# A change to a kernel

A Trainium2 kernel in raw Bass. Each change is traced through the code before it is run; then its result is given, and at the end why.

## The inputs

From the reference program:

~~~python
kernel_name = 'mk_xattn_ffn_d1_seqx_r4_3efd0d'
~~~

The reference program's inputs, by name, type and shape:

~~~text
x: float32 [8, 256, 256]
ctx_1024: float32 [8, 120, 256]
L0_xattn_Wq: float32 [256, 1024]
L0_xattn_bq: float32 [1024]
L0_xattn_Wk: float32 [256, 1024]
L0_xattn_bk: float32 [1024]
L0_xattn_Wv: float32 [256, 1024]
L0_xattn_bv: float32 [1024]
L0_xattn_Wo: float32 [1024, 256]
L0_xattn_bo: float32 [256]
L0_ffn_clip_x: float32 [1]
L0_ffn_clip_down: float32 [1]
L0_ffn_w_gate: float32 [704, 256]
L0_ffn_w_up: float32 [704, 256]
L0_ffn_w_down: float32 [256, 704]
~~~

## The kernel

This version passes the check below. Parts that the changes do not touch are left out, as marked.

~~~python
from contextlib import ExitStack
import concourse.bass as bass
from concourse import mybir
P = 128
B, SQ, DM = 8, 256, 256
SK = 120
H, D = 16, 64
I = 704
KT = DM // P
PAIRS = B // 2
SLOTS = H // 2
QT = SQ // P
TP = 2 * QT
PT = TP * P
NT = B * QT
IT = (I + P - 1) // P
ILAST = I - (IT - 1) * P
CH = NT // TP
WSCALE = 8.0
# ... lines 20 to 23 left out
EPS = 1e-5
WCHUNKS = 4
WC = H * D // WCHUNKS
OUT_LAG = 5
HALF = SLOTS // 2
def build(nc, x, ctx_in, Wq, bq, Wk, bk, Wv, bv, Wo, bo, clip_x, clip_down, w_gate, w_up, w_down, out):
    f32, f16, bf16 = mybir.dt.float32, mybir.dt.float16, mybir.dt.bfloat16
    ALU, ACT, X = mybir.AluOpType, mybir.ActivationFunctionType, mybir.AxisListType.X
    ds = bass.ds
    with ExitStack() as stack:
        def sem(name):
            return stack.enter_context(nc.semaphore(name))
        def sb(name, shape, dt, scope=stack):
            return scope.enter_context(nc.sbuf_tensor(name, shape, dt))
        x_sb = sb("x_sb", [P, NT, DM], f32)
# ... lines 39 to 43 left out
        minus_half = sb("minus_half", [P, NT], f32)
# ... lines 45 to 48 left out
        bo_row = sb("bo_row", [1, DM], f32)
        bo_all = sb("bo_all", [P, DM], f32)
        clips = sb("clips", [1, 2], f32)
        clip_exp = sb("clip_exp", [1, 2], f32)
        clip_scale = sb("clip_scale", [1, 2], f32)
        wg_f = sb("wg_f", [P, IT, DM], f32)
        wu_f = sb("wu_f", [P, IT, DM], f32)
        wd_f = sb("wd_f", [P, KT, IT * P], f32)
        wgT = sb("wgT", [P, KT, IT * P], bf16)
        wuT = sb("wuT", [P, KT, IT * P], bf16)
        wdT = sb("wdT", [P, IT, DM], bf16)
        xstats = sb("xstats", [P, NT, 6], f32)
        xmv = sb("xmv", [P, NT, 2], f32)
        xveps = sb("xveps", [P, NT], f32)
        xrstd = sb("xrstd", [P, NT], f32)
        stats = sb("stats", [P, TP, 6], f32)
# ... lines 65 to 71 stand in the diff
        wd_scale_all = sb("wd_scale_all", [P, DM], f32)
        attn = ExitStack()
        ctx_sb = sb("ctx_sb", [SK, 2, DM], f32, attn)
        W16 = {n: [sb(f"{n}_{part}", [P, KT, H * D], f16, attn) for part in ("hi", "lo")] for n in ("Wq", "Wk", "Wv")}
        Wo_f = sb("Wo_f", [P, SLOTS, DM], f32, attn)
        Wo16 = [sb(f"Wo_{part}", [P, SLOTS, DM], f16, attn) for part in ("hi", "lo")]
# ... lines 78 to 91 left out
        oT = [sb(f"oT_{part}", [P, SLOTS, PT], f16, attn) for part in ("hi", "lo")]
        stage = ExitStack()
        Wstage = {n: sb(f"{n}_stage", [P, KT, H * D], f32, stage) for n in ("Wq", "Wk", "Wv")}
        stage.close()
        late = ExitStack()
        xh2 = sb("xh2", [P, NT, DM], f32, late)
        w_int = {n: sb(f"{n}_int", [P, IT * DM], bf16, late) for n in ("gate", "up", "down")}
        late.close()
        attn.close()
# ... lines 101 to 107 stand in the diff
        xq = sb("xq", [P, NT, DM], bf16, ffn)
        xqT = sb("xqT", [P, KT, NT * P], bf16, ffn)
        sil = sb("sil", [P, 2, PT], f32, ffn)
        h = sb("h", [P, CH, IT, PT], f32, ffn)
        hq = sb("hq", [P, CH, IT, PT], bf16, ffn)
        y = sb("y", [P, NT, DM], f32, ffn)
        ffn.close()
        banks = [stack.enter_context(nc.psum_tensor(f"bank{n}", [P, 512], f32)) for n in range(8)]
        S_bank = banks[0:2]
        T_bank = [banks[n][:, :].bitcast(f16) for n in (2, 3)]
        PV_bank = banks[4:6]
# ... lines 119 to 125 stand in the diff
        w_scaled, w_hi, wq_lo, wkv_lo, wo_hi, wo_lo = sem("w_scaled"), sem("w_hi"), sem("wq_lo"), sem("wkv_lo"), sem("wo_hi"), sem("wo_lo")
        bias_cols, bias_scaled, clip_exp_done, bv_wide_done, bo_psum, bo_done = sem("bias_cols"), sem("bias_scaled"), sem("clip_exp_done"), sem("bv_wide_done"), sem("bo_psum"), sem("bo_done")
        bn_done, stats_done, rstd_done, ln_done, xb_done = (
            sem("bn_done"), sem("stats_done"), sem("rstd_done"), sem("ln_done"), sem("xb_done"))
        pool_chain, dve_chain = sem("pool_chain"), sem("dve_chain")
# ... lines 131 to 137 stand in the diff
        s_done = [sem("s_done0"), sem("s_done1")]
        max_done = [sem("max_done0"), sem("max_done1")]
        bias_done = [sem("bias_done0"), sem("bias_done1")]
        exp_done = [sem("exp_done0"), sem("exp_done1")]
        split_hi = [sem("split_hi0"), sem("split_hi1")]
        split_lo = [sem("split_lo0"), sem("split_lo1")]
        t_done = [sem("t_done0"), sem("t_done1")]
        pT_done = [sem("pT_done0"), sem("pT_done1")]
        pv_done = [sem("pv_done0"), sem("pv_done1")]
        rden_done = [sem("rden_done0"), sem("rden_done1")]
        o_done = [sem("o_done0"), sem("o_done1")]
        ot_done, ot_hi, ot_lo = sem("ot_done"), sem("ot_hi"), sem("ot_lo")
        out_done, out_added = sem("out_done"), sem("out_added")
        pad_done, wint_done, wT_psum, wT_done = sem("pad_done"), sem("wint_done"), sem("wT_psum"), sem("wT_done")
        diag_done, wds_psum, wds_done = sem("diag_done"), sem("wds_psum"), sem("wds_done")
        veps_done, peak_done = sem("veps_done"), sem("peak_done")
        peak_psum, prow_done, scale_psum, scale_done = sem("peak_psum"), sem("prow_done"), sem("scale_psum"), sem("scale_done")
        gscale_done = sem("gscale_done")
        xr_done, xq_done, xqT_psum, xqT_done = sem("xr_done"), sem("xq_done"), sem("xqT_psum"), sem("xqT_done")
        gate_done, up_done, sil_done, h_done, hr_done, hc_done, hq_done = (
            sem("gate_done"), sem("up_done"), sem("sil_done"), sem("h_done"), sem("hr_done"), sem("hc_done"), sem("hq_done"))
        down_done, y_done, res_done = sem("down_done"), sem("y_done"), sem("res_done")
        block = stack.enter_context(nc.Block())
        def exists(it, j, d):
            return not (is_first(it) and j + d < 0) and not (
                isinstance(it, int) and it == PAIRS - 1 and j + d >= SLOTS)
        def slot_no(it, j, d):
            return it * SLOTS + (j + d)
        def first(it, j, d, n=1):
            return is_first(it) and j + d < n
        def out_tile(it, j):
            n = j - OUT_LAG
            return it * SLOTS + n, n // SLOTS, n % TP, (n % SLOTS) // TP
        def has_out(it, j):
# ... lines 172 to 181 stand in the diff
        def is_last(it):
            return isinstance(it, int) and it == PAIRS - 1
        def is_first(it):
            return isinstance(it, int) and it == 0
        def finishes(it, j):
            _, off, t, half = out_tile(it, j)
# ... lines 188 to 199 left out
        def tile_of(tensor, row):
            return tensor[:, ds(row, 1), :].rearrange("p a d -> p (a d)")
        def n_q(it, j):
            return slot_no(it, j, 2) + 1
        def int_view(name):
            if name == "down":
                return w_int[name][:, :].rearrange("p (t n) -> p t n", t=KT)[:, :, 0:I]
# ... lines 207 to 212 stand in the diff
        def _(sp):
            x_v = x.rearrange("b (t p) d -> p (b t) d", p=P)
            sp.dma_start(x_sb[:, 0:TP, :], x_v[:, 0:TP, :]).then_inc(x_in[0], 16)
            ctx_v = ctx_in.rearrange("b k d -> k b d")
            sp.dma_start(ctx_sb[:, :, :], ctx_v[:, 0:2, :]).then_inc(ctx_in_s, 16)
            views = [(n, a.rearrange("(t p) n -> p t n", p=P)) for n, a in (("Wq", Wq), ("Wk", Wk), ("Wv", Wv))]
            for c in range(WCHUNKS):
                for n, a in views:
                    sp.dma_start(Wstage[n][:, :, c * WC:(c + 1) * WC], a[:, :, c * WC:(c + 1) * WC]).then_inc(w_in[c], 16)
                if c == 0:
                    sp.dma_start(x_sb[:, TP:2 * TP, :], x_v[:, TP:2 * TP, :]).then_inc(x_in[1], 16)
                    sp.dma_start(Wo_f[:, :, :], Wo.rearrange("(j p) n -> p j n", p=P)).then_inc(wo_in, 16)
# ... lines 225 to 240 left out
        def _(pool):
            count = [0]
            def link(ins):
                count[0] += 1
                ins.then_inc(pool_chain, 1)
                pool.wait_ge(pool_chain, count[0])
# ... lines 247 to 249 left out
            link(nc.gpsimd.memset(mask[:, :, :], 0.0))
            nc.gpsimd.affine_select(out=mask[:, :, :], in_=mask[:, :, :], compare_op=ALU.is_ge, fill=MASKED, base=0,
                                    pattern=[[0, 2], [-1, SK]], channel_multiplier=1).then_inc(ident_done, 1)
# ... lines 253 to 258 stand in the diff
                nc.gpsimd.tensor_tensor(xrstd[:, tiles], xveps[:, tiles], minus_half[:, tiles], ALU.pow).then_inc(rstd_done, 1)
            def second_rstd(pair):
                pool.wait_ge(mv_done, pair + 1)
                pool.sem_inc(pool_waited, 1)
                nc.gpsimd.tensor_scalar(veps[:, :], mv[:, :, 1], EPS, None, ALU.add).then_inc(veps_done, 1)
                pool.wait_ge(veps_done, pair + 1)
                nc.gpsimd.tensor_tensor(rstd[:, :], veps[:, :], minus_half[:, 0:TP], ALU.pow).then_inc(pool_rstd, 1)
            def add_bias(pair):
                pool.wait_ge(bo_done, 1)
                pool.wait_ge(ln_done, pair + 1)
                xs = x_sb[:, ds(pair * TP, TP), :]
                nc.gpsimd.tensor_tensor(xs, xs, bo_all[:, :].unsqueeze(1).broadcast_to((P, TP, DM)),
# ... lines 271 to 285 stand in the diff
                    if first(it, j, 1):
                        pool.wait_ge(consts_done, 5)
                    for hd in range(2):
# ... lines 289 to 291 left out
                        nc.gpsimd.tensor_tensor(prob16[:, ring, hd, 0], prob[:, ring, hd],
                                                ones[:, 0:SK].unsqueeze(1).broadcast_to((P, 4, SK)),
                                                ALU.mult).then_inc(split_hi[hd], 1)
                        pool.wait_ge(split_hi[hd], n + 1)
                        nc.gpsimd.tensor_tensor(prob16[:, ring, hd, 1], prob[:, ring, hd], prob16[:, ring, hd, 0],
                                                ALU.subtract).then_inc(split_lo[hd], 1)
# ... lines 298 to 300 left out
                if is_first(it) and j in W_STEPS:
                    weights_low(W_STEPS[j])
                if is_first(it) and j == 3:
                    add_bias(0)
                if has_next_pair(it) and j == 4:
# ... lines 306 to 320 stand in the diff
                nc.gpsimd.tensor_tensor(ys, ys, x_sb[:, 2 * n:2 * n + 2, :], ALU.add).then_inc(res_done, 1)
        @block.scalar
        def _(act):
            def aux(n, what, pair, bank=X_bank):
                act.wait_ge(aux_done, n + 1)
                if what > 0:
                    nc.scalar.activation(xT[0][:, what - 1, ds(pair * PT, PT)], bank[:, :], ACT.Copy).then_inc(aux_hi, 1)
                else:
                    nc.scalar.activation(cT[0][:, :, ds(pair * 2 * SK, 2 * SK)], bank[:, 0:KT * 2 * SK].rearrange("p (t n) -> p t n", t=KT),
                                         ACT.Copy).then_inc(aux_hi, 1)
# ... lines 331 to 343 stand in the diff
                aux(what, what, 0, banks[2 + what])
            def exps(it, j, hd):
                n, ring = slot_no(it, j, 1), (j + 1) % 2
# ... lines 347 to 353 left out
            def step(it, j):
                if exists(it, j, 2):
                    n, ring, slot = slot_no(it, j, 2), j % 2, (j + 2) % SLOTS
# ... lines 357 to 373 left out
                if exists(it, j, 0):
                    act.wait_ge(t_done[1], slot_no(it, j, 0) + 1)
                    nc.scalar.activation(probT[:, 1], T_bank[1][0:SK, :].rearrange("p (a u c) -> p a u c", a=2, u=4),
                                         ACT.Copy).then_inc(pT_done[1], 1)
                if exists(it, j, 1):
                    exps(it, j, 1)
                if exists(it, j, 2):
                    act.wait_ge(q_done, n_q(it, j))
                    nc.scalar.activation(q[0][:, j % 2, :], A_bank[:, :], ACT.Identity,
                                         bias=bq_sb[:, (j + 2) % SLOTS:(j + 2) % SLOTS + 1]).then_inc(q_hi, 1)
                if has_next_pair(it) and j in AUX_STEPS:
                    aux((it + 1) * 3 + AUX_STEPS[j], AUX_STEPS[j], it + 1)
                if is_first(it) and j in W_STEPS:
                    weights_hi(W_STEPS[j])
                if is_first(it) and j == -1:
# ... lines 389 to 395 stand in the diff
            def round_x(g):
                xs = xh2[:, g * TP:(g + 1) * TP, :]
                nc.scalar.activation(xs, xs, ACT.Copy, bias=ROUND, scale=scales[:, 1:2]).then_inc(xr_done, 1)
            def transposed_x(g):
                act.wait_ge(xqT_psum, g + 1)
                nc.scalar.activation(xqT[:, :, g * PT:(g + 1) * PT], xq_bank(g).rearrange("p (t n) -> p t n", t=KT),
                                     ACT.Copy).then_inc(xqT_done, 1)
# ... lines 403 to 406 left out
            act.wait_ge(gscale_done, 1)
            for n in range(CH * IT):
                if n % IT == 0 and n // IT + 2 < CH:
                    round_x(n // IT + 2)
# ... lines 411 to 420 stand in the diff
        @block.vector
        def _(dve):
            count = [0]
            def link(ins):
                count[0] += 1
                ins.then_inc(dve_chain, 1)
                dve.wait_ge(dve_chain, count[0])
# ... lines 428 to 434 left out
            def normalise(pair):
                if is_pair0(pair):
                    dve.wait_ge(rstd_done, 1)
                else:
                    dve.wait_ge(rstd_done, 2 if isinstance(pair, int) and pair == 1 else PAIRS)
                    dve.wait_ge(aux_done, 3 * pair)
                for t in range(TP):
                    row = pair * TP + t
# ... lines 443 to 445 left out
            def aux(n, what, pair, bank=X_bank):
                dve.wait_ge(aux_hi, n + 1)
                if what > 0:
                    nc.vector.tensor_tensor(xT[1][:, what - 1, ds(pair * PT, PT)], bank[:, :],
                                            xT[0][:, what - 1, ds(pair * PT, PT)], ALU.subtract).then_inc(aux_lo, 1)
                else:
# ... lines 452 to 458 stand in the diff
            dve.wait_ge(x_in[0], 16)
            first_stats(0, TP)
            nc.vector.memset(ones[:, :], 1.0).then_inc(consts_done, 1)
            nc.vector.memset(v[0][:, :, :, :, D:D + 1], WSCALE).then_inc(consts_done, 1)
# ... lines 463 to 487 left out
            def divide(it, j, hd):
# ... lines 489 to 493 left out
                nc.vector.tensor_tensor(o[:, :, hd, :], pv[:, :, 0:D], rden[:, hd].unsqueeze(2).broadcast_to((P, 4, D)),
                                        ALU.mult).then_inc(o_done[hd], 1)
            def add_out(it, j):
                n, off, t, half = out_tile(it, j)
                dve.wait_ge(out_done, n + 1)
                if half == 0:
                    dve.wait_ge(xb_done, it + off + 1)
# ... lines 501 to 513 stand in the diff
                        last = nc.vector.bn_aggr(mv[:, i], stats[:, i])
                    last.then_inc(mv_done, 1)
            def second_normalise(pair):
                dve.wait_ge(pool_rstd, pair + 1)
                for t in range(TP):
                    row = pair * TP + t
                    last = nc.vector.tensor_scalar(tile_of(xh2, row), tile_of(x_sb, row), mv[:, t, 0:1], rstd[:, t:t + 1],
                                                   ALU.subtract, ALU.mult)
                last.then_inc(xh2_done, 1)
            def second_peak(pair):
# ... lines 524 to 529 stand in the diff
                    nc.vector.memset(wg_f[ILAST:P, IT - 1, :], 1.0).then_inc(pad_done, 1)
                    nc.vector.memset(wu_f[ILAST:P, IT - 1, :], 1.0).then_inc(pad_done, 1)
                    nc.vector.memset(wdT[ILAST:P, IT - 1, :], 0.0).then_inc(pad_done, 1)
                    dve.wait_ge(pad_done, 3)
                if (is_first(it) and j in (6, 7)) or (is_last(it) and j == 0):
# ... lines 535 to 541 stand in the diff
                    for i in range(KT):
                        last = nc.vector.tensor_scalar(diag[:, i, :], ident[:, :], wscale[:, 2 * IT + i:2 * IT + i + 1], None, ALU.mult)
                    last.then_inc(diag_done, 1)
                    dve.wait_ge(clip_exp_done, 1)
# ... lines 546 to 554 stand in the diff
                    name, kt = WT_STEPS[j]
                    dve.wait_ge(wT_psum, j - min(WT_STEPS) + 1)
                    bank = X_bank[:, :].bitcast(bf16)
                    if name == "down":
                        nc.vector.tensor_copy(wdT[:, 0:IT - 1, kt * P:(kt + 1) * P],
                                              bank[:, 0:(IT - 1) * P].rearrange("p (i c) -> p i c", c=P))
                        nc.vector.tensor_copy(wdT[0:ILAST, IT - 1, kt * P:(kt + 1) * P],
                                              bank[0:ILAST, (IT - 1) * P:IT * P]).then_inc(wT_done, 1)
                    else:
                        dst = wgT if name == "gate" else wuT
                        nc.vector.memset(dst[:, kt, I:IT * P], 0.0)
                        nc.vector.tensor_copy(dst[:, kt, 0:I], bank[:, 0:I]).then_inc(wT_done, 1)
# ... lines 567 to 569 left out
            def step(it, j):
                if exists(it, j, 1):
                    row_maxima(it, j, 0)
                if exists(it, j, 2):
                    n, ring, slot = slot_no(it, j, 2), j % 2, (j + 2) % SLOTS
# ... lines 575 to 596 left out
                if is_first(it) and j == 3:
                    dve.wait_ge(wo_hi, 1)
                    nc.vector.scalar_tensor_tensor(out=Wo16[1][:, :, :], in0=Wo_f[:, :, :], scalar=WSCALE, in1=Wo16[0][:, :, :],
                                                   op0=ALU.mult, op1=ALU.subtract).then_inc(wo_lo, 1)
                if is_first(it) and j in STATS_STEPS:
                    p = STATS_STEPS[j]
                    dve.wait_ge(x_in[p], 16)
                    first_stats(p * TP, (p + 1) * TP)
                if has_next_pair(it) and j == 1:
# ... lines 606 to 611 stand in the diff
                    second_peak(it - 1)
                if exists(it, j, 2):
                    dve.wait_ge(q_hi, n_q(it, j))
                    nc.vector.scalar_tensor_tensor(out=q[1][:, j % 2, :], in0=A_bank[:, :],
                                                   scalar=bq_sb[:, (j + 2) % SLOTS:(j + 2) % SLOTS + 1],
                                                   in1=q[0][:, j % 2, :], op0=ALU.add, op1=ALU.subtract).then_inc(q_lo, 1)
                if exists(it, j, 0):
                    divide(it, j, 0)
                    divide(it, j, 1)
                if has_next_pair(it) and j in AUX_STEPS:
# ... lines 622 to 630 stand in the diff
                link(nc.vector.tensor_reduce(peak_row[:, 2 * which + 1:2 * which + 2], banks[7][0:1, 0:P], X, ALU.max))
                link(nc.vector.tensor_scalar(peak_row[:, 2 * which:2 * which + 1], peak_row[:, 2 * which + 1:2 * which + 2],
                                             clip_scale[:, which:which + 1], None, ALU.mult))
                nc.vector.reciprocal(peak_row[:, 2 * which + 1:2 * which + 2], peak_row[:, 2 * which:2 * which + 1])\
                    .then_inc(prow_done, 1)
                dve.wait_ge(scale_psum, which + 1)
                nc.vector.tensor_copy(scales[:, 2 * which:2 * which + 2], banks[7][:, 0:2]).then_inc(scale_done, 1)
            spread_scale(0)
            dve.wait_ge(scale_done, 1)
            nc.vector.tensor_scalar(gscale[:, :], wscale[:, 0:2 * IT], scales[:, 0:1], None, ALU.mult).then_inc(gscale_done, 1)
            def integers(dst, src, clipped, nth, done):
                nc.vector.tensor_scalar(dst, src, ROUND, QMAX, ALU.subtract, ALU.min).then_inc(clipped, 1)
                dve.wait_ge(clipped, nth)
                nc.vector.tensor_scalar(dst, dst, -QMAX - 1.0, None, ALU.max).then_inc(done, 1)
            def quantise_x(g):
                dve.wait_ge(xr_done, g + 1)
# ... lines 647 to 677 stand in the diff
                dve.wait_ge(hr_done, g + 1)
                integers(half_chunk(hq, g), half_chunk(h, g), hc_done, g + 1, hq_done)
                if g >= 2:
                    output(g - 2)
            output(2 * CH - 2)
            output(2 * CH - 1)
        @block.tensor
        def _(pe):
            def three(out_ap, lhs, rhs, start, stop):
                passes = ((0, 0), (0, 1), (1, 0))
                for n, (a, b) in enumerate(passes):
                    last = nc.tensor.matmul(out_ap, lhs(a), rhs(b), start=start and n == 0, stop=stop and n == 2)
                return last
            def aux(n, what, pair, bank=X_bank):
# ... lines 692 to 695 left out
                else:
                    pe.wait_ge(ctx_in_s, (pair + 1) * 16)
                    for kt in range(KT):
                        for b in range(2):
                            at = (kt * 2 + b) * SK
# ... lines 701 to 703 left out
            pe.wait_ge(ident_done, 2)
            for what in range(3):
                aux(what, what, 0, banks[2 + what])
# ... lines 707 to 712 stand in the diff
                    cols = slice(slot * P, (slot + 1) * P)
                    if is_first(it):
                        pe.wait_ge(wkv_lo, 2 * (slot // 2) + 2 if off == 0 else 2 * WCHUNKS)
                    if has_out(it, j - 1):
                        pe.wait_ge(out_added, out_tile(it, j - 1)[0] + 1)
                    elif not first(it, j, 2):
                        pe.wait_ge(kv_lo, n)
# ... lines 720 to 729 left out
                if exists(it, j, 1):
# ... lines 731 to 735 left out
                    for hd in range(2):
# ... lines 737 to 741 left out
                        for u in range(4):
                            qt, b = u // 2, u % 2
                            at = (b * QT + qt) * P
                            last = three(S_bank[hd][:, u * SK:(u + 1) * SK],
# ... lines 746 to 751 stand in the diff
                        pe.wait_ge(split_lo[hd], n + 1)
                        if not first(it, j, 0):
                            pe.wait_ge(pT_done[hd], n)
                        if hd == 0 and has_next_pair(it) and (j - 1) in AUX_STEPS:
                            pe.wait_ge(aux_lo, (it + 1) * 3 + AUX_STEPS[j - 1] + 1)
                        if hd == 0 and is_last(it) and (j - 1) in WT_STEPS:
                            pe.wait_ge(wT_done, j - min(WT_STEPS))
                        for part in range(2):
                            for u in range(4):
                                at = (part * 4 + u) * P
                                last = nc.tensor.transpose(T_bank[hd][0:SK, at:at + P], prob16[:, ring, hd, part, u], ident16[:, :])
                        last.then_inc(t_done[hd], 1)
                    if hd == 0 and exists(it, j, -1):
# ... lines 765 to 767 left out
                        pe.wait_ge(q_lo, slot_no(it, j, 1) + 1 if exists(it, j, 1) else PAIRS * SLOTS)
                        for t in range(TP):
                            b, qt = t // QT, t % QT
# ... lines 771 to 790 stand in the diff
                    if is_first(it):
                        pe.wait_ge(wq_lo, slot // 2 + 1 if off == 0 else WCHUNKS)
                    if exists(it, j, -1):
                        pe.wait_ge(ot_lo, slot_no(it, j, -1) + 1)
                    elif not first(it, j, 2):
# ... lines 796 to 800 left out
                if exists(it, j, 0):
# ... lines 802 to 804 left out
                    if exists(it, j, 1):
                        pe.wait_ge(kv_lo, slot_no(it, j, 1) + 1)
                    for hd in range(2):
                        pe.wait_ge(pT_done[hd], n + 1)
                        if not first(it, j, 0):
                            pe.wait_ge(o_done[hd], n)
                        for u in range(4):
                            b, head = u % 2, 2 * (j % 2) + hd
                            at = u * (D + 1)
                            last = three(PV_bank[hd][:, at:at + D + 1], lambda a: probT[:, hd, a, u],
                                         lambda a: v[a][:, (j // 2) % 2, b, head, :], True, True)
                        last.then_inc(pv_done[hd], 1)
# ... lines 817 to 823 stand in the diff
                if has_next_pair(it) and j in AUX_STEPS:
                    pe.wait_ge(pT_done[0], slot_no(it, j, 0) + 1)
                    aux((it + 1) * 3 + AUX_STEPS[j], AUX_STEPS[j], it + 1)
# ... lines 827 to 833 stand in the diff
                        src = int_view(name)[:, kt, i * P:i * P + rows] if name == "down" else int_view(name)[:, i, kt * P:(kt + 1) * P]
                        last = nc.tensor.transpose(bank[0:rows if name == "down" else P, i * P:(i + 1) * P], src, identb[:, :])
                    last.then_inc(wT_psum, 1)
                if is_last(it) and j == max(WT_STEPS) + 1:
                    pe.wait_ge(wT_done, len(WT_STEPS))
# ... lines 839 to 842 left out
            def spread_scale(which):
                pe.wait_ge(peak_done, which + 1)
                nc.tensor.transpose(banks[7][0:1, 0:P], peak[:, which:which + 1], ident[:, :]).then_inc(peak_psum, 1)
# ... lines 846 to 859 left out
            for n in range(CH * IT):
                c, i = n // IT, n % IT
                if i == 0:
# ... lines 863 to 871 stand in the diff
                    last.then_inc(done, 1)
            spread_scale(1)
            for n in range(2 * CH):
# ... lines 875 to 901 left out
~~~

## The check

Each version is built for the chip and then run in the instruction-level simulator with its race detector on. The run must end, and the outputs must be finite and agree with the reference within bounds. A version can fail by a data race, a semaphore race, a deadlock, NaN or inf, wrong values, a read of memory that it has not written, or a refusal by the build. The simulator fills memory that was never written with NaN and refuses most reads of bytes that still belong to an earlier tile. The race detector takes semaphore waits and drains, with what follows from them, as order. Queue order serves between TensorE's matmuls and transposes, except in the row-tile case below; on another engine it does not order a compute instruction's write after an earlier compute instruction's read, whatever the distance. It also counts as data races, when nothing orders them, two engines on one PSUM bank and 32-partition quadrant, reads included; two matmuls from different row tiles of one tiling mode into one bank and quadrant; and two Pool instructions in which different Q7 cores both read or both write the same 16 partitions, the cores being counted from each operand's start partition. A wait on an engine's compute instruction covers its earlier compute instructions. Most reads of SBUF or PSUM bytes last written under another tensor's name are refused, padding included.

## Change 1, to the kernel above

~~~diff
--- before.py
+++ after.py
@@ -65,7 +65,7 @@
         mv = sb("mv", [P, TP, 2], f32)
         veps = sb("veps", [P, TP], f32)
         rstd = sb("rstd", [P, TP], f32)
-        xpeak = sb("xpeak", [P, PAIRS], f32)
+        xpeak = sb("xpeak", [P, PAIRS - 1 + TP], f32)
         wscale = sb("wscale", [P, 2 * IT + KT], f32)
         wrecip = sb("wrecip", [P, 2 * IT + KT], f32)
         diag = sb("diag", [P, KT, P], f32)
@@ -101,7 +101,8 @@
         ffn = ExitStack()
         peak = sb("peak", [P, 2], f32, ffn)
         peaks = sb("peaks", [P, CH * IT], f32, ffn)
-        lows = sb("lows", [P, CH * IT], f32, ffn)
+        lows = sb("lows", [P, CH * IT // 3], f32, ffn)
+        up_sb = sb("up_sb", [P, 2, PT], f32, ffn)
         peak_row = sb("peak_row", [1, 4], f32, ffn)
         scales = sb("scales", [P, 4], f32, ffn)
         gscale = sb("gscale", [P, 2 * IT], f32, ffn)
@@ -119,7 +120,7 @@
         A_bank = banks[6]
         C_bank = banks[7]
         x_in = [sem(f"x_in{p}") for p in range(PAIRS)]
-        ctx_in_s, bias_in, row_in, wo_in, ffn_w_in = sem("ctx_in_s"), sem("bias_in"), sem("row_in"), sem("wo_in"), sem("ffn_w_in")
+        ctx_in_s, bias_in, bo_in, clip_in, wo_in, ffn_w_in = sem("ctx_in_s"), sem("bias_in"), sem("bo_in"), sem("clip_in"), sem("wo_in"), sem("ffn_w_in")
         w_in = [sem(f"w_in{c}") for c in range(WCHUNKS)]
         stored = sem("stored")
         ident_done, consts_done = sem("ident_done"), sem("consts_done")
@@ -131,7 +132,7 @@
         pool_waited, dve_waited = sem("pool_waited"), sem("dve_waited")
         mv_done, pool_rstd, xh2_done, xpeak_done = sem("mv_done"), sem("pool_rstd"), sem("xh2_done"), sem("xpeak_done")
         bn2_done, wmax_done, wscale_done, wround_done = sem("bn2_done"), sem("wmax_done"), sem("wscale_done"), sem("wround_done")
-        low_done, xc_done = sem("low_done"), sem("xc_done")
+        low_done, xc_done, h_pool, up_copied = sem("low_done"), sem("xc_done"), sem("h_pool"), sem("up_copied")
         aux_done, aux_hi, aux_lo = sem("aux_done"), sem("aux_hi"), sem("aux_lo")
         q_done, q_hi, q_lo = sem("q_done"), sem("q_hi"), sem("q_lo")
         kv_done, kv_hi, kv_lo = sem("kv_done"), sem("kv_hi"), sem("kv_lo")
@@ -172,10 +173,12 @@
             n = j - OUT_LAG
             return not (isinstance(it, int) and it == 0 and n < 0) and not (
                 isinstance(it, int) and it == PAIRS - 1 and n >= SLOTS)
+        def out_bank(it, j):
+            return S_bank[j % 2] if is_last(it) and j >= SLOTS else C_bank
         def has_next_pair(it):
             return not (isinstance(it, int) and it == PAIRS - 1)
         AUX_STEPS = {2: 0, 3: 1, 4: 2}
-        WT_STEPS = {2: ("gate", 0), 3: ("gate", 1), 4: ("up", 0), 5: ("up", 1), 6: ("down", 0), 7: ("down", 1)}
+        WT_STEPS = {3: ("gate", 0), 4: ("gate", 1), 5: ("up", 0), 6: ("up", 1), 7: ("down", 0), 8: ("down", 1)}
         W_STEPS = {-2: 1, -1: 2, 1: 3}
         STATS_STEPS = {-1: 1, 4: 2, 5: 3}
         X_bank = banks[2]
@@ -207,6 +210,12 @@
             return w_int[name][:, :].rearrange("p (t n) -> p t n", t=IT)
         def xq_bank(g):
             return banks[4 + g % 2][:, :].bitcast(bf16)
+        def on_pool(n):
+            return n % 3 == 0
+        def n_pool(n):
+            return n // 3 + 1
+        def n_dve(n):
+            return n + 1 - n_pool(n)
         def half_chunk(tensor, g):
             return tensor[:, g // 2, :, (g % 2) * 2 * P:(g % 2 + 1) * 2 * P]
         @block.sync
@@ -253,6 +262,7 @@
             link(nc.gpsimd.memset(minus_half[:, :], -0.5))
             for i, src in enumerate((bq, bk, bv)):
                 pool.dma_start(bias_rows[i * SLOTS:(i + 1) * SLOTS, :], src.rearrange("(j p) -> j p", p=P)).then_inc(bias_in, 16)
+            pool.dma_start(bo_row[:, :], bo.rearrange("(a n) -> a n", a=1)).then_inc(bo_in, 16)
             def first_rstd(tiles, nth):
                 pool.wait_ge(stats_done, nth)
                 link(nc.gpsimd.tensor_scalar(xveps[:, tiles], xmv[:, tiles, 1], EPS, None, ALU.add))
@@ -271,15 +281,14 @@
                                         ALU.add).then_inc(xb_done, 1)
             def weights_low(c):
                 cols = slice(c * WC, (c + 1) * WC)
-                for i, n in ((1, "Wk"), (2, "Wv")):
+                for i, n in enumerate(("Wk", "Wv")):
                     pool.wait_ge(w_hi, 3 * c + i + 1)
                     nc.gpsimd.tensor_tensor(W16[n][1][:, :, cols], Wstage[n][:, :, cols], W16[n][0][:, :, cols],
                                             ALU.subtract).then_inc(wkv_lo, 1)
             first_rstd(slice(0, TP), 1)
             weights_low(0)
-            pool.dma_start(bo_row[:, :], bo.rearrange("(a n) -> a n", a=1)).then_inc(row_in, 16)
-            pool.dma_start(clips[:, 0:1], clip_x.rearrange("(a n) -> a n", a=1)).then_inc(row_in, 16)
-            pool.dma_start(clips[:, 1:2], clip_down.rearrange("(a n) -> a n", a=1)).then_inc(row_in, 16)
+            pool.dma_start(clips[:, 0:1], clip_x.rearrange("(a n) -> a n", a=1)).then_inc(clip_in, 16)
+            pool.dma_start(clips[:, 1:2], clip_down.rearrange("(a n) -> a n", a=1)).then_inc(clip_in, 16)
             def step(it, j):
                 if exists(it, j, 1):
                     n, ring = slot_no(it, j, 1), (j + 1) % 2
@@ -306,15 +315,26 @@
                     add_bias(it + 1)
                 if not is_first(it) and j == SECOND_LN:
                     second_rstd(it - 1)
-                if is_last(it) and j in (0, 1, 2):
+                if is_last(it) and j in (1, 2, 3):
                     pool.wait_ge(wscale_done, 1)
-                    w, at, tiles, width = ((wg_f, 0, IT, DM), (wu_f, IT, IT, DM), (wd_f, 2 * IT, KT, I))[j]
+                    w, at, tiles, width = ((wg_f, 0, IT, DM), (wu_f, IT, IT, DM), (wd_f, 2 * IT, KT, I))[j - 1]
                     for i in range(tiles):
                         last = nc.gpsimd.tensor_scalar(w[:, i, 0:width], w[:, i, 0:width], wrecip[:, at + i:at + i + 1],
                                                        ROUND, ALU.mult, ALU.add)
                     last.then_inc(wround_done, 1)
             run_steps(nc.gpsimd, step)
-            second_rstd(PAIRS - 1)
+            for t in range(TP):
+                pool.wait_ge(mv_done, PAIRS + t)
+                nc.gpsimd.tensor_scalar(veps[:, t:t + 1], mv[:, t, 1:2], EPS, None, ALU.add).then_inc(veps_done, 1)
+                pool.wait_ge(veps_done, PAIRS + t)
+                nc.gpsimd.tensor_tensor(rstd[:, t:t + 1], veps[:, t:t + 1], minus_half[:, 0:1], ALU.pow).then_inc(pool_rstd, 1)
+            for n in range(CH * IT):
+                if on_pool(n):
+                    p = n_pool(n) - 1
+                    pool.wait_ge(up_copied, p + 1)
+                    pool.wait_ge(sil_done, n + 1)
+                    nc.gpsimd.tensor_tensor(h[:, n // IT, n % IT, :], up_sb[:, p % 2, :], sil[:, n % 2, :],
+                                            ALU.mult).then_inc(h_pool, 1)
             for n in range(2 * CH):
                 pool.wait_ge(y_done, n + 1)
                 ys = y[:, 2 * n:2 * n + 2, :]
@@ -331,13 +351,13 @@
             def weights_hi(c):
                 act.wait_ge(w_in[c], 48)
                 cols = slice(c * WC, (c + 1) * WC)
+                for n in ("Wk", "Wv"):
+                    nc.scalar.activation(Wstage[n][:, :, cols], Wstage[n][:, :, cols], ACT.Copy, scale=WSCALE).then_inc(w_scaled, 1)
+                for i, n in enumerate(("Wk", "Wv")):
+                    act.wait_ge(w_scaled, 2 * c + i + 1)
+                    nc.scalar.activation(W16[n][0][:, :, cols], Wstage[n][:, :, cols], ACT.Copy).then_inc(w_hi, 1)
                 nc.scalar.activation(W16["Wq"][0][:, :, cols], Wstage["Wq"][:, :, cols], ACT.Copy,
                                      scale=WSCALE).then_inc(w_hi, 1)
-                for i, n in ((1, "Wk"), (2, "Wv")):
-                    nc.scalar.activation(Wstage[n][:, :, cols], Wstage[n][:, :, cols], ACT.Copy, scale=WSCALE).then_inc(w_scaled, 1)
-                for i, n in ((1, "Wk"), (2, "Wv")):
-                    act.wait_ge(w_scaled, 2 * c + i)
-                    nc.scalar.activation(W16[n][0][:, :, cols], Wstage[n][:, :, cols], ACT.Copy).then_inc(w_hi, 1)
             aux(0, 0, 0, banks[2])
             weights_hi(0)
             for what in (1, 2):
@@ -389,7 +409,7 @@
                     act.wait_ge(wo_in, 16)
                     nc.scalar.activation(Wo16[0][:, :, :], Wo_f[:, :, :], ACT.Copy, scale=WSCALE).then_inc(wo_hi, 1)
                 if is_first(it) and j == 4:
-                    act.wait_ge(row_in, 16 * 3)
+                    act.wait_ge(clip_in, 16 * 2)
                     nc.scalar.activation(clip_exp[:, :], clips[:, :], ACT.Exp, scale=-1.0).then_inc(clip_exp_done, 1)
             run_steps(nc.scalar, step)
             nc.scalar.activation(clip_exp[:, :], clips[:, :], ACT.Silu)
@@ -411,10 +431,19 @@
                 if n % IT == 1 and n // IT + 1 < CH:
                     transposed_x(n // IT + 1)
                 act.wait_ge(gate_done, n + 1)
-                if n >= 2:
-                    act.wait_ge(h_done, n - 1)
+                if n >= 2 and on_pool(n - 2):
+                    act.wait_ge(h_pool, n_pool(n - 2))
+                elif n >= 2:
+                    act.wait_ge(h_done, n_dve(n - 2))
                 nc.scalar.activation(sil[:, n % 2, :], banks[n % 2][:, :], ACT.Silu,
                                      scale=gscale[:, n % IT:n % IT + 1]).then_inc(sil_done, 1)
+                if on_pool(n):
+                    p = n_pool(n) - 1
+                    act.wait_ge(up_done, n + 1)
+                    if p >= 2:
+                        act.wait_ge(h_pool, p - 1)
+                    nc.scalar.activation(up_sb[:, p % 2, :], banks[2 + n % 2][:, :], ACT.Copy,
+                                         scale=gscale[:, IT + n % IT:IT + n % IT + 1]).then_inc(up_copied, 1)
             act.wait_ge(scale_done, 2)
             for g in range(2 * CH):
                 nc.scalar.activation(half_chunk(h, g), half_chunk(h, g), ACT.Copy, bias=ROUND, scale=scales[:, 3:4]).then_inc(hr_done, 1)
@@ -452,7 +481,7 @@
                     nc.vector.tensor_tensor(cT[1][:, :, ds(pair * 2 * SK, 2 * SK)], bank[:, 0:KT * 2 * SK].rearrange("p (t n) -> p t n", t=KT),
                                             cT[0][:, :, ds(pair * 2 * SK, 2 * SK)], ALU.subtract).then_inc(aux_lo, 1)
             def wq_low(c):
-                dve.wait_ge(w_hi, 3 * c + 1)
+                dve.wait_ge(w_hi, 3 * c + 3)
                 cols = slice(c * WC, (c + 1) * WC)
                 nc.vector.scalar_tensor_tensor(out=W16["Wq"][1][:, :, cols], in0=Wstage["Wq"][:, :, cols], scalar=WSCALE,
                                                in1=W16["Wq"][0][:, :, cols], op0=ALU.mult, op1=ALU.subtract).then_inc(wq_lo, 1)
@@ -501,13 +530,16 @@
                 else:
                     dve.wait_ge(out_added, n - TP + 1)
                 row = tile_of(x_sb, (it + off) * TP + t)
-                nc.vector.scalar_tensor_tensor(out=row, in0=C_bank[:, 0:DM], scalar=1.0 / WSCALE, in1=row,
+                nc.vector.scalar_tensor_tensor(out=row, in0=out_bank(it, j)[:, 0:DM], scalar=1.0 / WSCALE, in1=row,
                                                op0=ALU.mult, op1=ALU.add).then_inc(out_added, 1)
             def second_stats(it, off, t):
                 dve.wait_ge(out_added, (it + off) * SLOTS + TP + t + 1)
                 dve.sem_inc(dve_waited, 1)
                 nc.vector.bn_stats(stats[:, t], tile_of(x_sb, (it + off) * TP + t)).then_inc(bn2_done, 1)
-                if t == TP - 1:
+                if is_last(it) and off == 0:
+                    dve.wait_ge(bn2_done, it * TP + t + 1)
+                    nc.vector.bn_aggr(mv[:, t], stats[:, t]).then_inc(mv_done, 1)
+                elif t == TP - 1:
                     dve.wait_ge(bn2_done, (it + off + 1) * TP)
                     dve.sem_inc(dve_waited, 1)
                     for i in range(TP):
@@ -524,6 +556,14 @@
                 dve.wait_ge(xh2_done, pair + 1)
                 nc.vector.tensor_reduce(xpeak[:, ds(pair, 1)], xh2[:, ds(pair * TP, TP), :].rearrange("p t d -> p (t d)"), X,
                                         ALU.max, apply_absolute_value=True).then_inc(xpeak_done, 1)
+            def last_tile(t):
+                row, nth = (PAIRS - 1) * TP + t, PAIRS + t
+                dve.wait_ge(pool_rstd, nth)
+                nc.vector.tensor_scalar(xh2[:, row, :], x_sb[:, row, :], mv[:, t, 0:1], rstd[:, t:t + 1],
+                                        ALU.subtract, ALU.mult).then_inc(xh2_done, 1)
+                dve.wait_ge(xh2_done, nth)
+                nc.vector.tensor_reduce(xpeak[:, nth - 1:nth], xh2[:, row, :], X, ALU.max,
+                                        apply_absolute_value=True).then_inc(xpeak_done, 1)
             def weight_work(it, j):
                 if is_first(it) and j == 6:
                     dve.wait_ge(ffn_w_in, 16 * 5)
@@ -535,7 +575,7 @@
                     at, w = ((0, wg_f[:, :, :]), (IT, wu_f[:, :, :]), (2 * IT, wd_f[:, :, 0:I]))[(j - 6) % SLOTS]
                     tiles = KT if j == 0 else IT
                     nc.vector.tensor_reduce(wscale[:, at:at + tiles], w, X, ALU.max, apply_absolute_value=True).then_inc(wmax_done, 1)
-                if is_last(it) and j == 0:
+                if is_last(it) and j == 1:
                     dve.wait_ge(wmax_done, 3)
                     link(nc.vector.tensor_scalar(wscale[:, :], wscale[:, :], 1.0 / QMAX, None, ALU.mult))
                     nc.vector.reciprocal(wrecip[:, :], wscale[:, :]).then_inc(wscale_done, 1)
@@ -546,9 +586,9 @@
                     link(nc.vector.tensor_scalar(clip_scale[:, :], clip_exp[:, :], 1.0, None, ALU.add))
                     link(nc.vector.reciprocal(clip_scale[:, :], clip_scale[:, :]))
                     link(nc.vector.tensor_scalar(clip_scale[:, :], clip_scale[:, :], 1.0 / QMAX, None, ALU.mult))
-                if is_last(it) and j in (1, 2, 3):
-                    dve.wait_ge(wround_done, j)
-                    name, w = (("gate", wg_f[:, :, :]), ("up", wu_f[:, :, :]), ("down", wd_f[:, :, 0:I]))[j - 1]
+                if is_last(it) and j in (2, 3, 4):
+                    dve.wait_ge(wround_done, j - 1)
+                    name, w = (("gate", wg_f[:, :, :]), ("up", wu_f[:, :, :]), ("down", wd_f[:, :, 0:I]))[j - 2]
                     nc.vector.tensor_scalar(int_view(name), w, ROUND, None, ALU.subtract).then_inc(wint_done, 1)
             def transposed_weight(it, j):
                 if is_last(it) and j in WT_STEPS:
@@ -606,6 +646,8 @@
                     normalise(it + 1)
                 if finishes(it, j):
                     second_stats(it, *finishes(it, j))
+                if is_last(it) and j >= SLOTS + OUT_LAG - TP + 1:
+                    last_tile(j - (SLOTS + OUT_LAG - TP + 1))
                 if not is_first(it) and j == SECOND_LN + 1:
                     second_normalise(it - 1)
                 if not is_first(it) and j == SECOND_LN + 2:
@@ -622,9 +664,8 @@
                     aux((it + 1) * 3 + AUX_STEPS[j], AUX_STEPS[j], it + 1)
                 transposed_weight(it, j)
             run_steps(nc.vector, step)
-            second_normalise(PAIRS - 1)
-            second_peak(PAIRS - 1)
-            dve.wait_ge(xpeak_done, PAIRS)
+            last_tile(TP - 1)
+            dve.wait_ge(xpeak_done, PAIRS - 1 + TP)
             nc.vector.tensor_reduce(peak[:, 0:1], xpeak[:, :], X, ALU.max).then_inc(peak_done, 1)
             def spread_scale(which):
                 dve.wait_ge(peak_psum, which + 1)
@@ -647,31 +688,29 @@
                 integers(xq[:, g * TP:(g + 1) * TP, :], xh2[:, g * TP:(g + 1) * TP, :], xc_done, g + 1, xq_done)
             quantise_x(0)
             quantise_x(1)
-            def smallest(n):
-                dve.wait_ge(h_done, n + 1)
-                nc.vector.tensor_reduce(lows[:, n:n + 1], h[:, n // IT, n % IT, :], X, ALU.min,
-                                        negate=True).then_inc(low_done, 1)
-            dve.wait_ge(gscale_done, 1)
             for n in range(CH * IT):
                 c, i = n // IT, n % IT
                 if i == 2 and c + 2 < CH:
                     quantise_x(c + 2)
-                dve.wait_ge(up_done, n + 1)
-                dve.wait_ge(sil_done, n + 1)
-                nc.vector.tensor_tensor_reduce(out=h[:, c, i, :], in0=banks[2 + n % 2][:, :], in1=sil[:, n % 2, :],
-                                               scale=gscale[:, IT + i:IT + i + 1], scalar=-3.0e38, op0=ALU.mult, op1=ALU.max,
-                                               accum_out=peaks[:, n:n + 1]).then_inc(h_done, 1)
-                if n:
-                    smallest(n - 1)
-            smallest(CH * IT - 1)
-            dve.wait_ge(low_done, CH * IT)
-            link(nc.vector.tensor_tensor(peaks[:, :], peaks[:, :], lows[:, :], ALU.max))
+                if not on_pool(n):
+                    dve.wait_ge(up_done, n + 1)
+                    dve.wait_ge(sil_done, n + 1)
+                    nc.vector.tensor_tensor_reduce(out=h[:, c, i, :], in0=banks[2 + n % 2][:, :], in1=sil[:, n % 2, :],
+                                                   scale=gscale[:, IT + i:IT + i + 1], scalar=0.0, op0=ALU.mult, op1=ALU.max,
+                                                   accum_out=peaks[:, n:n + 1]).then_inc(h_done, 1)
+                if n % 3 == 2:
+                    dve.wait_ge(h_pool, n_pool(n))
+                    nc.vector.tensor_reduce(peaks[:, n - 2:n - 1], h[:, c, i - 2, :], X, ALU.max, apply_absolute_value=True)
+                    dve.wait_ge(h_done, n_dve(n))
+                    nc.vector.tensor_reduce(lows[:, n // 3:n // 3 + 1], h[:, c, i - 1:i + 1, :].rearrange("p i t -> p (i t)"),
+                                            X, ALU.min, negate=True).then_inc(low_done, 1)
+            dve.wait_ge(low_done, CH * IT // 3)
+            link(nc.vector.tensor_tensor(peaks[:, 0:CH * IT // 3], peaks[:, 0:CH * IT // 3], lows[:, :], ALU.max))
             nc.vector.tensor_reduce(peak[:, 1:2], peaks[:, :], X, ALU.max).then_inc(peak_done, 1)
             spread_scale(1)
             def output(n):
                 dve.wait_ge(down_done, n + 1)
-                ys = y[:, 2 * n:2 * n + 2, :]
-                nc.vector.scalar_tensor_tensor(out=ys, in0=banks[n % 4][:, :].rearrange("p (t d) -> p t d", t=2),
+                nc.vector.scalar_tensor_tensor(out=y[:, 2 * n:2 * n + 2, :], in0=banks[n % 4][:, :].rearrange("p (t d) -> p t d", t=2),
                                                scalar=scales[:, 2:3], in1=wd_scale_all[:, :].unsqueeze(1).broadcast_to((P, 2, DM)),
                                                op0=ALU.mult, op1=ALU.mult).then_inc(y_done, 1)
             for g in range(2 * CH):
@@ -707,6 +746,22 @@
             pe.wait_ge(bias_in, 16 * 3)
             nc.tensor.transpose(S_bank[1][:, 0:3 * SLOTS], bias_rows[:, :], ident[0:3 * SLOTS, 0:3 * SLOTS]).then_inc(bias_cols, 1)
             pe.wait_ge(aux_lo, 3)
+            def out_projection(it, j):
+                n, _, t, half = out_tile(it, j)
+                pe.wait_ge(ot_lo, slot_no(it, j, -2) + 1 if exists(it, j, -2) else PAIRS * SLOTS)
+                if is_first(it) and j == OUT_LAG:
+                    pe.wait_ge(wo_lo, 1)
+                if exists(it, j, 2):
+                    pe.wait_ge(kv_lo, slot_no(it, j, 2) + 1)
+                elif not (is_last(it) and j >= SLOTS):
+                    pe.wait_ge(out_added, n)
+                elif j >= SLOTS + 2:
+                    pe.wait_ge(out_added, n - 1)
+                for i in range(HALF):
+                    slot = half * HALF + i
+                    last = three(out_bank(it, j)[:, 0:DM], lambda a: oT[a][:, slot, t * P:(t + 1) * P],
+                                 lambda a: Wo16[a][:, slot, :], i == 0, i == HALF - 1)
+                last.then_inc(out_done, 1)
             def step(it, j):
                 if exists(it, j, 2):
                     n, slot, off = slot_no(it, j, 2), (j + 2) % SLOTS, (j + 2) // SLOTS
@@ -746,6 +801,8 @@
                                          lambda a: q[a][rows, ring, at:at + P],
                                          lambda a: k[a][rows, ring, b * SK:(b + 1) * SK], False, u == 3)
                         last.then_inc(s_done[hd], 1)
+                if is_last(it) and j == SLOTS:
+                    out_projection(it, j)
                 for hd in range(2):
                     if exists(it, j, 0):
                         n, ring = slot_no(it, j, 0), j % 2
@@ -771,20 +828,8 @@
                             last = nc.tensor.transpose(A_bank[:, t * P:(t + 1) * P],
                                                        o[:, qt * 2 + b].rearrange("p h d -> p (h d)"), ident[:, :])
                         last.then_inc(ot_done, 1)
-                if has_out(it, j):
-                    n, _, t, half = out_tile(it, j)
-                    pe.wait_ge(ot_lo, slot_no(it, j, -2) + 1 if exists(it, j, -2) else PAIRS * SLOTS)
-                    if is_first(it) and j == OUT_LAG:
-                        pe.wait_ge(wo_lo, 1)
-                    if exists(it, j, 2):
-                        pe.wait_ge(kv_lo, slot_no(it, j, 2) + 1)
-                    else:
-                        pe.wait_ge(out_added, n)
-                    for i in range(HALF):
-                        slot = half * HALF + i
-                        last = three(C_bank[:, 0:DM], lambda a: oT[a][:, slot, t * P:(t + 1) * P],
-                                     lambda a: Wo16[a][:, slot, :], i == 0, i == HALF - 1)
-                    last.then_inc(out_done, 1)
+                if has_out(it, j) and not (is_last(it) and j == SLOTS):
+                    out_projection(it, j)
                 if exists(it, j, 2):
                     n, slot, off = slot_no(it, j, 2), (j + 2) % SLOTS, (j + 2) // SLOTS
                     cols = slice(slot * P, (slot + 1) * P)
@@ -817,7 +862,7 @@
                 if is_first(it) and j == -1:
                     pe.wait_ge(bv_wide_done, 1)
                     pe.wait_ge(wo_in, 16)
-                    pe.wait_ge(row_in, 16 * 3)
+                    pe.wait_ge(bo_in, 16)
                     for s in range(SLOTS):
                         nc.tensor.matmul(PV_bank[1][:, 0:DM], bv_wide[:, s, :], Wo_f[:, s, :], start=s == 0, stop=False)
                     nc.tensor.matmul(PV_bank[1][:, 0:DM], ones[0:1, :], bo_row[:, :], start=False, stop=True).then_inc(bo_psum, 1)
@@ -827,7 +872,10 @@
                 if is_last(it) and j in WT_STEPS:
                     name, kt = WT_STEPS[j]
                     pe.wait_ge(wint_done, ("gate", "up", "down").index(name) + 1)
-                    pe.wait_ge(pT_done[0], slot_no(it, j, 0) + 1)
+                    if j < SLOTS:
+                        pe.wait_ge(pT_done[0], slot_no(it, j, 0) + 1)
+                    else:
+                        pe.wait_ge(wT_done, j - min(WT_STEPS))
                     bank = X_bank[:, :].bitcast(bf16)
                     for i in range(IT):
                         rows = P if i < IT - 1 else ILAST
@@ -863,9 +911,13 @@
                     if c + 1 < CH:
                         transpose_x(c + 1)
                     pe.wait_ge(xqT_done, c + 1)
-                for w, bank, done, read in ((wgT, banks[n % 2], gate_done, sil_done), (wuT, banks[2 + n % 2], up_done, h_done)):
-                    if n >= 2:
-                        pe.wait_ge(read, n - 1)
+                for w, bank, done in ((wgT, banks[n % 2], gate_done), (wuT, banks[2 + n % 2], up_done)):
+                    if n >= 2 and w is wgT:
+                        pe.wait_ge(sil_done, n - 1)
+                    elif n >= 2 and on_pool(n - 2):
+                        pe.wait_ge(up_copied, n_pool(n - 2))
+                    elif n >= 2:
+                        pe.wait_ge(h_done, n_dve(n - 2))
                     for kt in range(KT):
                         last = nc.tensor.matmul(bank[:, :], w[:, kt, i * P:(i + 1) * P], xqT[:, kt, c * PT:(c + 1) * PT],
                                                 start=kt == 0, stop=kt == KT - 1)
~~~

### Trace

1. The hunks in order.
- `xpeak` becomes [P, 7].
- `lows` shrinks to 8 columns, and `up_sb` [P,2,512] f32 is new in the ffn scope.
- `row_in` splits into `bo_in` and `clip_in`; `h_pool` and `up_copied` are added.
- `out_bank` sends the last pair's steps j>=8 to `S_bank[j % 2]`; `WT_STEPS` moves to 3..8.
- `on_pool`, `n_pool` and `n_dve` are helper counts.
- Pool: DMA order, `weights_low` counts, rounding at j=1,2,3, a per-tile rstd tail, and a multiply loop into `h`.
- ACT: `weights_hi` order, `clip_in` wait, SiLU waits, `up_sb` copies.
- DVE: `wq_low` count, `add_out` bank, per-tile aggregation, `last_tile`, weight steps one later, new FFN loop, `output` wording.
- PE: `out_projection` moved ahead at j=8, `bo_in` wait, WT wait at j=8, FFN bank waits.

2. Weight counts. `weights_hi(c)` now raises `w_hi` for Wk (3c+1), Wv (3c+2), Wq (3c+3). Pool waits `3 * c + i + 1` with i=0,1, giving 3c+1 and 3c+2. DVE `wq_low` waits 3c+3. For c=0 these are 1, 2, 3; for c=3 they are 10, 11, 12. `w_scaled` waits are 2c+1 and 2c+2, against two increments per chunk. Each low part therefore reads a finished high part.

3. Small DMAs. `bo_in` gets one 16 and PE waits 16. `clip_in` gets 32 and ACT waits 32, the full total, so a partial completion of either DMA cannot pass. All printed `row_in` uses are replaced; left-out lines cannot be checked.

4. Does the weight shift keep its chain? DVE j=1 computes `wscale` after `wmax_done` 3 (the third reduction is at j=0). Pool j=1 rounds gate and reaches `wround_done` 1; DVE j=2 waits 1, and PE j=3 waits `wint_done` 1. For down: Pool j=3, DVE j=4, PE j=7 and 8. Pool's index is `[j - 1]` and DVE's is `[j - 2]`, so gate, up, down line up.

5. X_bank is bank 2, also `T_bank[0]`. At j=4 the T transposes wait `wT_done` 4-3=1, and at j=7 they wait 4. WT at j=7 waits `pT_done[0]` 32. At j=8 there is no slot for that wait, and `wT_done` 5 replaces it, which is the j=7 evacuation. DVE's last `probT` copy out of the bank was already waited for at j=7. The j=9 step waits 6. Closed.

6. Can the last pair's output overwrite live scores? j=8 writes bank 0 with n=27, j=9 bank 1. The last scores are slot 31, issued at j=6. PE's T transposes at j=7 wait `split_lo[hd]` 32 for both heads; Pool's split follows ACT's exp, which follows the row maximum. So both readers of both S banks have finished before j=8. Reuse: j=10 has n=29 and waits `out_added` 28, the j=8 add; j=11 waits 29; j=12 waits 30. The add uses the same `out_bank(it, j)`. C_bank at j=6 and 7 still waits n.

7. Does moving the j=8 projection before the last o transpose block? It waits `ot_lo` 31, slot 30, which is transposed by PE at j=7. It reads slots 0..3 for t=3, which are complete. Nothing needed for `ot_lo` 31 is issued after this point by PE, so no cycle forms.

8. Last layer norm. `mv_done` reaches 3 over pairs 0..2, then rises once for each t. Pool waits 4..7; `veps_done` and `pool_rstd` follow the same counts. `second_stats` finishes tiles at j=9..12 on the printed formula. `last_tile` at j=10, 11, 12 takes t=0,1,2, and t=3 follows `run_steps`. It waits `pool_rstd` 4+t, then `xh2_done` 4+t, and writes `xpeak` columns 3..6. The final wait is 7, and all seven columns are written. The range of `run_steps` is left out; outputs end at j=12.

9. Reuse of `mv`, `veps`, `rstd` by pair 3: could pair 2's readers still be active? DVE's `second_normalise(2)` waits `pool_rstd` 3, and `second_peak(2)` waits `xh2_done` 3, before j=9 since those steps must fit the 0..7 middle trips. Pool's new `veps` write waits `mv_done` 4, which follows both. `stats[t]` is rewritten after later `out_added` waits that cover the old aggregation.

10. FFN counts. Pool takes n=0,3,...,21, eight chunks; DVE takes sixteen. At n=2, ACT waits `h_pool` 1 before overwriting `sil[0]`. At n=3 it waits `h_done` n_dve(1)=1. At n=23, n-2=21 waits `h_pool` 8. `up_sb`: p=2 waits `h_pool` 1, p=7 waits 6, the chunk that last used the buffer. PE's up bank: n=2 waits `up_copied` 1, n=3 waits `h_done` 1, n=23 waits `up_copied` 8. Gate waits `sil_done` n-1.

11. Legality. Pool reads `up_sb` and `sil` and writes `h`, all SBUF; the Trainium skill's PSUM page bars Pool from PSUM, and ACT does that read instead. ACT's Copy with an AP scale is already used in `round_x`. All 512 columns of `up_sb` are written before Pool waits `up_copied`.

12. The removed `dve.wait_ge(gscale_done, 1)`: is DVE's read of its own `gscale` write unordered? The Trainium skill's Vector page says queue draining alone does not make such a read safe. The first DVE product is n=1 and waits `sil_done` 2; ACT raised that after `act.wait_ge(gscale_done, 1)`. The order holds through ACT.

13. Peaks. At n=2 DVE waits `h_pool` 1, reduces |h| of n=0 into `peaks[0]`, waits `h_done` 2, and reduces chunks 1 and 2 into `lows[0]`. At n=23, `h_pool` 8, `h_done` 16, `lows[7]`, with i-1:i+1 = 4:6 inside the chunk. `low_done` 8 covers the unsignalled `peaks` writes. Seed 0.0 is harmless for an absolute maximum. ACT's rounding of `h` follows `scale_done` 2, which transitively covers Pool's `h` writes.

14. Could the loop cycle? DVE at n=2 waits Pool for n=0, which needs ACT's n=0 and PE's up 0. `quantise_x(2)` precedes that wait and needs ACT's `round_x(2)` at n=0. PE needs it only at n=6. No cycle.

15. Placement. ffn tensors after `lows` shift by about 4 KiB. `up_sb` lies over `ctx_sb` and part of Wq high, read last by PE long before `up_done`. `h` ends near 74 KB from the attn base; the printed attn tensors are 59,392 bytes, and f16 hi/lo `xT` adds 16,384, so `xh2` begins beyond 75 KB. `y` may reach it but is written after the last quantisation.

16. Forecast: no fault stands. The riskiest new access is PE's write to `S_bank[0]` at j=8, closed by the `split_lo[hd]` 32 waits at j=7. Residual doubt lies in the left-out step range and left-out lines that may use moved semaphores.

Verdict before the run: it passes the check (chance of passing: 86 in 100).

### Result

The version passed the check.

## Why change 1 passed

A near version failed with a data race:

~~~text
PsumBankConflict: PSUM bank conflict (core 0): PE WRITE(bank2) and the earlier DVE READ(bank2) both use PSUM bank 2, partitions 0-31, and nothing orders them: the earlier instruction is DVE instruction #588 and engine PE is only synchronized with DVE instructions through #586.
Prior Instruction I-2345 : DVE TensorCopy out=[dt.bfloat16@wdT_set+1280:[[1536, 64], [1, 128]]] in=[dt.bfloat16@bank2_set+640:[[1024, 64], [1, 128]]]  update:S[wT_done]++1
[cut]
~~~

From that version to this one:

~~~diff
--- before.py
+++ after.py
@@ -873,5 +873,8 @@
                     name, kt = WT_STEPS[j]
                     pe.wait_ge(wint_done, ("gate", "up", "down").index(name) + 1)
-                    pe.wait_ge(pT_done[0], min(slot_no(it, j, 0) + 1, PAIRS * SLOTS))
+                    if j < SLOTS:
+                        pe.wait_ge(pT_done[0], slot_no(it, j, 0) + 1)
+                    else:
+                        pe.wait_ge(wT_done, j - min(WT_STEPS))
                     bank = X_bank[:, :].bitcast(bf16)
                     for i in range(IT):
~~~

The easiest place to break is the last weight transpose. `WT_STEPS` now ends with `8: ("down", 1)`, one step past the last slot. Through j=7, PE's T transposes into bank 2 wait `pe.wait_ge(wT_done, j - min(WT_STEPS))`, so DVE has emptied the earlier weight tile before PE reuses the bank. That block sits under `exists(it, j, 0)`, which is false at j=8 in the last pair.

The near version had only `min(slot_no(it, j, 0) + 1, PAIRS * SLOTS)` there. At j=8 this is min(33, 32) = 32, the `pT_done[0]` value already awaited at j=7. It says nothing about DVE's copy of ("down", 0).

The message names that copy: 64 partitions (`ILAST`), `wdT` offset 1280 = 5*256 with kt=0, updating `wT_done`. PE was synchronised with DVE only through #586, the reader being #588.

This version's `else` branch waits `wT_done` 8 - 3 = 5, which that copy raises. Its wait also covers DVE's earlier copy of the first five tiles. The rule, two engines on one bank and quadrant unordered, comes from the message. The Trainium skill's PSUM page states the same as a hardware error; the near version on a chip is not run.

The trace in hindsight. The forecast was right. Step 5 decided it: it noted that at j=8 "there is no slot for that wait" and that `wT_done` 5 is the j=7 evacuation, the very pair in the near version's message. Step 16 instead named PE's write to `S_bank[0]` at j=8 the riskiest new access; the near run shows the bank 2 reuse was exposed too.



Step 8's j=9 to 12 rests partly on the left-out body of `finishes`, step 9 on the unprinted value of `SECOND_LN`, and step 15 on left-out allocations. The pass settles these doubts, and the range of `run_steps`, for the simulator only.

To carry over. When a step that reuses a PSUM bank moves past the last slot, list which waits came from blocks guarded by `exists`, and check that the bank's last reader is still awaited; a clamped count may only repeat a wait already met.
